# A change to a kernel

A Trainium2 kernel in raw Bass. Each change is traced through the code before it is run; then its result is given, and at the end why.

## The inputs

From the reference program:

~~~python
kernel_name = 'mk_gps_d2_gnn_r32_a1f4c3'
~~~

The reference program's inputs, by name, type and shape:

~~~text
x: float32 [3125, 256]
src: int32 [53125]
dst: int32 [53125]
L0_gnn_eps_down: float32 []
L0_gnn_W1_down: float32 [256, 64]
L0_gnn_lng_down: float32 [64]
L0_gnn_lnb_down: float32 [64]
L0_gnn_W2_down: float32 [64, 256]
L0_gnn_eps_up: float32 []
L0_gnn_W1_up: float32 [256, 64]
L0_gnn_lng_up: float32 [64]
L0_gnn_lnb_up: float32 [64]
L0_gnn_W2_up: float32 [64, 256]
L0_gnn_ln1_g: float32 [256]
L0_gnn_ln1_b: float32 [256]
L0_gnn_ln2_g: float32 [256]
L0_gnn_ln2_b: float32 [256]
L0_gnn_dir_emb: float32 [2, 256]
L0_mix_Wqkv: float32 [768, 256]
L0_mix_ln1_g: float32 [256]
L0_mix_ln1_b: float32 [256]
L0_mix_W1: float32 [256, 256]
L0_mix_b1: float32 [256]
L0_mix_W2: float32 [256, 256]
L0_mix_b2: float32 [256]
L0_mix_ln2_g: float32 [256]
L0_mix_ln2_b: float32 [256]
L0_ffn_gamma: float32 [256]
L0_ffn_beta: float32 [256]
L0_ffn_Wr: float32 [256, 8]
L0_ffn_br: float32 [8]
L0_ffn_W1: float32 [8, 256, 512]
L0_ffn_b1: float32 [8, 512]
L0_ffn_W2: float32 [8, 512, 256]
L0_ffn_b2: float32 [8, 256]
L1_gnn_W1: float32 [256, 256]
L1_gnn_b1: float32 [256]
L1_gnn_W2: float32 [256, 256]
L1_gnn_att_src: float32 [256]
L1_gnn_att_dst: float32 [256]
L1_gnn_b2: float32 [256]
L1_mix_Wq: float32 [256, 256]
L1_mix_Wkv: float32 [512, 256]
L1_mix_Wproj: float32 [256, 256]
L1_mix_bproj: float32 [256]
L1_ffn_gate_w: float32 [256, 16]
L1_ffn_gate_b: float32 [16]
L1_ffn_w1: float32 [16, 256, 512]
L1_ffn_w2: float32 [16, 256, 512]
L1_ffn_w3: float32 [16, 512, 256]
~~~

## The kernel

This version passes the check below. Parts that the changes do not touch are left out, as marked.

~~~python
from contextlib import ExitStack
import concourse.bass as bass
from concourse import mybir
F32 = mybir.dt.float32
F32R = mybir.dt.float32r
BF16 = mybir.dt.bfloat16
F16 = mybir.dt.float16
I32 = mybir.dt.int32
ALU = mybir.AluOpType
ACT = mybir.ActivationFunctionType
AX = mybir.AxisListType
NODES = 3125
# ... lines 13 to 15 left out
ROWS = 125
TILES = NODES // ROWS
GROUP = 5
# ... lines 19 to 34 left out
START = 4
# ... lines 36 to 57 left out
        for sem in self.sems[self.stage % 2][:count]:
# ... lines 59 to 64 left out
    def sb(self, name, shape, dt=F32):
        return self.stack.enter_context(self.nc.sbuf_tensor(f"{self.stage}_{name}", list(shape), dt))
    def ps(self, name, shape=(128, 512), dt=F32):
        return self.stack.enter_context(self.nc.psum_tensor(f"{self.stage}_{name}", list(shape), dt))
    def sem(self, name):
        assert name not in self.signals
        self.signals[name] = self.unused.pop(0)
        return self.signals[name]
# ... lines 73 to 76 left out
def layer_norm_stats(dve, nc, src, stats, mv, var_eps, n):
    for u in range(n):
        nc.vector.bn_stats(stats[:, u, :], src(u))
    dve.drain()
    for u in range(n):
        nc.vector.bn_aggr(mv[:, u, :], stats[:, u, :])
    dve.drain()
    return nc.vector.tensor_scalar(var_eps[:], mv[:, :, 1], LN_EPS, None, ALU.add)
def layer_norm_affine(dve, nc, src, out, mv, std, rstd, std_ready, value, gain, shift):
    for u in range(GROUP):
        nc.vector.scalar_tensor_tensor(out(u), src(u), mv[:, u, 0:1], gain, ALU.subtract, ALU.mult)
# ... lines 88 to 91 left out
        last = nc.vector.scalar_tensor_tensor(out(u), out(u), rstd[:, u:u + 1], shift, ALU.mult, ALU.add)
# ... lines 93 to 115 left out
        last = nc.scalar.activation(dst[:, k, 4 * ROWS:GROWS], banks[2][:, k * ROWS:(k + 1) * ROWS], fn, **more)
# ... lines 117 to 132 left out
    for step in early:
# ... lines 134 to 162 left out
def pair_rows(K, sp, g, sem):
    tiles = slice(g * GROUP, (g + 1) * GROUP)
    view = K.pair[0:2 * NODES].rearrange("(n t p) c -> n p t c", n=2, p=ROWS)
    rows_dma(sp, K.XN[:, tiles, :], view[0, :, tiles, :], sem)
    rows_dma(sp, K.Y[:, tiles, :], view[1, :, tiles, :], sem)
def front(nc, K, stage, w_y, y_width, w_kv, w_q, y_scale, x_from=None, x_landed=None, next_sems=0, edges=None):
    with ExitStack() as st:
# ... lines 170 to 173 left out
        stats, mv = m.sb("stats", (ROWS, GROUP, 6)), m.sb("mv", (ROWS, GROUP, 2))
# ... lines 175 to 235 left out
        def _(dve):
# ... lines 237 to 244 left out
            def statistics(g, b):
                if x_from is not None:
                    dve.wait_ge(x_in[b], (g - b) * 16 + 32 + START)
                elif isinstance(g, int):
                    dve.wait_ge(x_in[b], x_full + START)
                    for part in (K.XN, K.Y):
# ... lines 251 to 254 left out
                layer_norm_stats(dve, nc, lambda u: K.X[:, g * GROUP + u, :], stats, mv, var_eps,
                                 GROUP).then_inc(var_ready, 1)
            def normalise(g, b):
# ... lines 258 to 263 left out
                for u in range(GROUP):
                    last = nc.vector.tensor_scalar(xn[:, u, :], K.X[:, g * GROUP + u, :], mv[:, u, 0:1],
                                                   rstd[:, u:u + 1], ALU.subtract, ALU.mult)
                last.then_inc(xn_ready, 1)
            def group(g, b, then):
                for u in range(GROUP):
# ... lines 270 to 272 left out
                    if y_scale is None:
                        nc.vector.tensor_scalar(K.Y[:, t, 0:y_width], y, 0.0, None, ALU.add).then_inc(y_used, 1)
                    else:
                        nc.vector.tensor_scalar(K.Y[:, t, 0:y_width], y, y_scale[:, bass.ds(t, 1)], None,
# ... lines 277 to 299 left out
                if y_scale is None:
                    split3(dve, nc, K.Y[:, tiles, 0:y_width], y_rest[:],
                           [K.Yp[:, tiles, i * y_width:(i + 1) * y_width] for i in range(3)])
                else:
                    split2(dve, nc, K.Y[:, tiles, 0:y_width],
# ... lines 305 to 325 left out
        def _(pool):
# ... lines 327 to 330 left out
            def add(g, b):
# ... lines 332 to 335 left out
                nc.gpsimd.tensor_tensor(K.X[:, tiles, :], K.X[:, tiles, :], K.Y[:, tiles, :], ALU.add).then_inc(x_added, 1)
# ... lines 337 to 420 left out
class MixDown:
    def __init__(self, nc, stack, D):
        def sb(name, shape):
            return stack.enter_context(nc.sbuf_tensor("md_" + name, list(shape), F32))
# ... lines 425 to 430 left out
        self.eps1 = sb("eps1", (ROWS, 1))
# ... lines 432 to 434 left out
    def load(self, sp, sem):
# ... lines 436 to 445 left out
        sp.dma_start(self.eps1[:], D[gnn + "eps_down"].partition_broadcast(ROWS)).then_inc(sem, 16)
# ... lines 447 to 449 left out
def mix_and_down(nc, K, D):
    W, N = K.md, (TILES + 1) // 2
    WIDE = 2 * ROWS
    with ExitStack() as st:
# ... lines 454 to 459 left out
        hid = [m.sb(f"hid{i}", (ROWS, 2, 64)) for i in range(3)]
# ... lines 461 to 466 left out
        stats, mv = m.sb("stats", (ROWS, 2, 6)), m.sb("mv", (ROWS, 2, 2))
# ... lines 468 to 476 left out
        zh_done, hid_done, hid_t_done, w_done, base_done, row_done, zr_done, g_done, x1_done, xt_done, yy_done, y_done = (
            m.sem(n) for n in ("zh_done", "hid_done", "hid_t_done", "w_done", "base_done", "row_done", "zr_done",
# ... lines 479 to 484 left out
        def live(s):
            return 0 <= s < N
        def tiles(s):
            return 2 * s, min(2, TILES - 2 * s)
# ... lines 489 to 495 left out
        def _(dve):
            v = nc.vector
            v.tensor_scalar(W.eps1[:], W.eps1[:], 1.0, None, ALU.add)
            v.tensor_tensor(crow[:], W.flat[:, 0, :], W.flat[:, 1, :], ALU.add).then_inc(made, 1)
            v.memset(K.Yp[:, :, 192:256], 0.0)
            def moments(s, n, src, which):
                dve.drain()
                for u in range(n):
                    v.bn_stats(stats[:, u, :], src[:, u, :])
                dve.drain()
                for u in range(n):
                    v.bn_aggr(mv[:, u, :], stats[:, u, :])
                dve.drain()
                v.tensor_scalar(neg[which][:, s % 4, 0:n], mv[:, 0:n, 0], -1.0, None, ALU.mult)
                v.tensor_scalar(var[which][:, s % 4, 0:n], mv[:, 0:n, 1], LN_EPS, None,
                                ALU.add).then_inc(var_ready[which], 1)
            def shifts(s, which):
                n = tiles(s)[1]
                dve.wait_ge(rstd_ready[which], s + 1 + START)
                v.tensor_tensor(shift[which][:, s % 4, 0:n], neg[which][:, s % 4, 0:n], rstd[which][:, s % 4, 0:n],
                                ALU.mult).then_inc(shift_ready[which], 1)
# ... lines 517 to 544 left out
            def hidden(s):
                t, n = tiles(s)
                if s >= 3:
                    dve.wait_ge(zh_done, s - 2 + START)
                v.scalar_tensor_tensor(hid[s % 3][:, 0:n, :], K.Y[:, t:t + n, :], W.eps1[:], K.AGG[:, t:t + n, :],
                                       ALU.mult, ALU.add)
# ... lines 551 to 562 left out
            def split(s):
                t, n = tiles(s)
                dve.wait_ge(y_done, s + 1 + START)
                v.tensor_tensor(rest[s % 2][:, 0:n, :], K.Y[:, t:t + n, :], K.Yp[:, t:t + n, 0:64], ALU.subtract)
# ... lines 567 to 571 left out
            for s in range(-3, N + 6):
                if live(s + 3):
                    hidden(s + 3)
# ... lines 575 to 582 left out
                if live(s + 3):
                    moments(s + 3, tiles(s + 3)[1], hid[(s + 3) % 3], HID)
# ... lines 585 to 602 left out
        def _(act):
            def normalise(s, dst, src, which, done):
                act.wait_ge(shift_ready[which], s + 1 + START)
                for u in range(tiles(s)[1]):
                    last = nc.scalar.activation(dst[:, u, :], src[:, u, :], ACT.Identity,
                                                bias=shift[which][:, s % 4, u:u + 1],
                                                scale=rstd[which][:, s % 4, u:u + 1])
# ... lines 610 to 615 left out
            def turned(s, dst, bank, gain, ready, done):
                act.wait_ge(ready, s + 1 + START)
                wide = tiles(s)[1] * ROWS
                for k in range(KC):
                    last = nc.scalar.activation(dst[:, k, 0:wide], bank[:, k * WIDE:k * WIDE + wide], ACT.Identity,
                                                bias=W.tall[:, gain + 1, k:k + 1], scale=W.tall[:, gain, k:k + 1])
# ... lines 622 to 626 left out
            def gelu(s):
# ... lines 628 to 631 left out
                for h in range(KC):
                    last = nc.scalar.activation(ht[s % 2][:, h, 0:wide], ps_h[:, h * WIDE:h * WIDE + wide], ACT.Gelu,
                                                bias=W.b1[:, h:h + 1])
# ... lines 635 to 639 left out
            def hidden(s):
                if s >= 2:
                    act.wait_ge(hid_done, s - 1 + START)
                normalise(s, zh[s % 2], hid[s % 3], HID, zh_done)
            def hidden_turned(s):
                wide = tiles(s)[1] * ROWS
                act.wait_ge(hid_done, s + 1 + START)
                if s >= 2:
                    act.wait_ge(w_done, s - 1 + START)
                nc.scalar.activation(hid_t[s % 2][:, 0:wide], ps_s[0:64, 0:wide], ACT.Relu, bias=W.thin[:, 1:2],
                                     scale=W.thin[:, 0:1]).then_inc(hid_t_done, 1)
# ... lines 651 to 659 left out
            def narrow(s):
# ... lines 661 to 664 left out
                nc.scalar.activation(K.Y[:, t:t + n, :], y, ACT.Copy).then_inc(y_done, 1)
            for s in range(-3, N + 6):
                if live(s - 4):
                    rows_turned(s - 4)
                if live(s + 1):
                    hidden(s + 1)
# ... lines 671 to 685 left out
        def _(pool):
# ... lines 687 to 689 left out
            def wide(n, s):
                return W.wide[:, n, :].unsqueeze(1).broadcast_to([ROWS, tiles(s)[1], C])
            def root(s, which):
                n = tiles(s)[1]
                pool.wait_ge(var_ready[which], s + 1 + START)
                p.tensor_tensor(rstd[which][:, s % 4, 0:n], var[which][:, s % 4, 0:n], half[:, 0:n],
                                ALU.pow).then_inc(rstd_ready[which], 1)
# ... lines 697 to 742 left out
        def _(pe):
# ... lines 744 to 753 left out
            def turn(s, bank, src, ready, used, done):
# ... lines 755 to 757 left out
                for k in range(KC):
                    for u in range(tiles(s)[1]):
                        last = nc.tensor.transpose(bank[:, k * WIDE + u * ROWS:k * WIDE + (u + 1) * ROWS],
                                                   src[:, u, k * 128:(k + 1) * 128], K.ident_f[0:ROWS, 0:ROWS])
                last.then_inc(done, 1)
            def up(s):
# ... lines 764 to 767 left out
                for h in range(KC):
                    for k in range(KC):
                        last = nc.tensor.matmul(ps_h[:, h * WIDE:h * WIDE + wide], W.w1[:, k, h * 128:(h + 1) * 128],
                                                x1t[s % 2][:, k, 0:wide], start=(k == 0), stop=(k == KC - 1))
                last.then_inc(h_done, 1)
            def out(s):
# ... lines 774 to 776 left out
                for u in range(tiles(s)[1]):
                    bank = ps_o[0:ROWS, u * C:(u + 1) * C]
                    nc.tensor.matmul(bank, K.ones[0:1, 0:ROWS], crow[:], start=True, stop=False)
                    for k in range(KC):
                        last = nc.tensor.matmul(bank, ht[s % 2][:, k, u * ROWS:(u + 1) * ROWS], W.w2[:, k, :],
                                                start=False, stop=(k == KC - 1))
                last.then_inc(o_done, 1)
            def hidden(s):
                pe.wait_ge(zh_done, s + 1 + START)
                if s >= 1:
                    pe.wait_ge(hid_t_done, s + START)
                if s >= 6:
                    pe.wait_ge(y_done, s - 5 + START)
                for u in range(tiles(s)[1]):
                    last = nc.tensor.transpose(ps_s[0:64, u * ROWS:(u + 1) * ROWS], zh[s % 2][:, u, :],
                                               K.ident_f[0:ROWS, 0:ROWS])
                last.then_inc(hid_done, 1)
            def rows(s):
# ... lines 795 to 797 left out
                for u in range(tiles(s)[1]):
                    last = nc.tensor.matmul(ps_w[0:ROWS, u * C:(u + 1) * C], hid_t[s % 2][:, u * ROWS:(u + 1) * ROWS],
                                            W.wg[:], start=True, stop=True)
                last.then_inc(w_done, 1)
            def narrow(s):
# ... lines 803 to 806 left out
                for u in range(tiles(s)[1]):
                    for k in range(KC):
                        last = nc.tensor.matmul(ps_s[0:ROWS, 256 + u * 64:256 + (u + 1) * 64],
                                                xt[s % 2][:, k, u * ROWS:(u + 1) * ROWS], W.wy[:, k, :],
# ... lines 811 to 813 left out
            for s in range(-3, N + 6):
# ... lines 815 to 828 left out
                if live(s + 2):
                    hidden(s + 2)
class Edges:
    def __init__(self, nc, stack, banks):
        def sb(name, shape, dt=F32):
            return stack.enter_context(nc.sbuf_tensor("edges_" + name, list(shape), dt))
# ... lines 835 to 938 left out
def build_adjacency(nc, K, D):
    with ExitStack() as st:
        m = Memory(nc, st, "adj", K.banks)
        E = K.edges
# ... lines 943 to 997 left out
        def _(pool):
            K.banks.arm(pool, MIX_SEMS)
            def sums(t, b, i):
# ... lines 1001 to 1005 left out
                nc.gpsimd.tensor_tensor(K.AGG[:, t, :], two_parts[b][:], parts[b][:, 128:192], ALU.add)
# ... lines 1007 to 1168 left out
class GinUp:
    LOADS = 9
    def __init__(self, nc, stack, D):
        def sb(name, shape):
            return stack.enter_context(nc.sbuf_tensor("gu_" + name, list(shape), F32))
        self.D = D
        self.w2, self.eps1 = sb("w2", (64, C)), sb("eps1", (ROWS, 1))
        self.thin, self.wide = sb("thin", (64, 2)), sb("wide", (ROWS, 2, C))
        self.extra = sb("extra", (ROWS, 3, C))
    def load(self, sp, sem):
# ... lines 1179 to 1183 left out
        sp.dma_start(self.eps1[:], D[g + "eps_up"].partition_broadcast(ROWS)).then_inc(sem, 16)
        for n, name in enumerate(("lng_up", "lnb_up")):
            sp.dma_start(self.thin[:, n:n + 1], D[g + name + "_cols"]).then_inc(sem, 16)
        sp.dma_start(self.wide[:, 0, :], D[g + "ln2_g"].partition_broadcast(ROWS)).then_inc(sem, 16)
        sp.dma_start(self.wide[:, 1, :], D[g + "ln2_b"].partition_broadcast(ROWS)).then_inc(sem, 16)
def gin_up(nc, K):
    cuts = [(a, min(a + 500, NODES)) for a in range(0, NODES, 500)]
    W = K.gu
    with ExitStack() as st:
        m = Memory(nc, st, "up", K.banks)
        adj_t = K.adj_in + [K.QT[0:ROWS, i // 2, :].bitcast(BF16)[:, (i % 2) * NODES:(i % 2 + 1) * NODES] for i in range(4)]
        agg_t = m.sb("agg_t", (128, NODES))
        ps = [m.ps(f"ps{i}") for i in range(7)]
        arrived = [m.sem(f"in{i}") for i in range(8)]
        used, summed, moved, turned, w_in = (m.sem(n) for n in ("used", "summed", "moved", "turned", "w_in"))
        block = m.block()
        @block.gpsimd
        def _(pool):
            K.banks.arm(pool, SETTLE_SEMS)
        @block.sync
        def _(sp):
            def load(t):
                rows_dma(sp, adj_t[t % 8], K.adj_t[t:t + 1].rearrange("t p n -> (t p) n"), arrived[t % 8])
            for t in range(4, 8):
                load(t)
            W.load(sp, w_in)
            for t in range(8, TILES):
                sp.wait_ge(used, t - 7 + START)
                load(t)
            for c in range(8):
                sp.wait_ge(arrived[c], ((TILES + 7 - c) // 8 - (c < 4)) * 32 + START)
            sp.wait_ge(w_in, W.LOADS * 16 + START)
        @block.tensor
        def _(pe):
            def tile(t):
                pe.wait_ge(arrived[t % 8], (t // 8 + (t % 8 >= 4)) * 32 + START)
                for half in range(2):
                    for n, (a, z) in enumerate(cuts):
                        last = nc.tensor.matmul(ps[n][:, 0:z - a], K.Yp[:, t, half * 128:half * 128 + 128],
                                                adj_t[t % 8][:, a:z], start=(t == 0 and half == 0),
                                                stop=(t == TILES - 1 and half == 1))
                        if t == TILES - 1 and half == 1:
                            last.then_inc(summed, 1)
                if t < TILES - 1:
                    last.then_inc(used, 1)
            for t in range(TILES):
                tile(t)
            for t in range(TILES):
                pe.wait_ge(moved, ((t + 1) * ROWS + 499) // 500 + START)
                last = nc.tensor.transpose(ps[t // 4][0:ROWS, (t % 4) * 128:(t % 4) * 128 + 128],
                                           agg_t[:, t * ROWS:(t + 1) * ROWS], K.ident_f[:])
                if t % 4 == 3 or t == TILES - 1:
                    last.then_inc(turned, 1)
        @block.scalar
        def _(act):
            for i, (a, z) in enumerate(cuts):
                act.wait_ge(summed, i + 1 + START)
                nc.scalar.activation(agg_t[:, a:z], ps[i][:, 0:z - a], ACT.Copy).then_inc(moved, 1)
        @block.vector
        def _(dve):
            v = nc.vector
            dve.wait_ge(w_in, W.LOADS * 16 + START)
            v.tensor_scalar(W.eps1[:], W.eps1[:], 1.0, None, ALU.add)
# ... lines 1247 to 1252 stand in the diff
                    v.tensor_tensor(dst[:, tiles, :], dst[:, tiles, :],
                                    W.extra[:, n, :].unsqueeze(1).broadcast_to([ROWS, GROUP, C]), ALU.add)
            for i in range(7):
                n = min(4, TILES - 4 * i)
                dve.wait_ge(turned, i + 1 + START)
                v.tensor_reduce(K.AGG[:, 4 * i:4 * i + n, :],
                                ps[i][0:ROWS, 0:n * 128].rearrange("p (t i f) -> p t f i", i=2, f=64),
                                AX.X, ALU.add)
class Experts:
    def __init__(self, layer):
        self.layer = layer
        self.n = 8 if layer == 0 else 16
        self.slot_tiles = (2 * NODES + self.n * 127) // 128
        assert self.slot_tiles % 8 == 0
        self.hidden = 512
        self.ring = 8
        self.parts = 4 if layer == 0 else 3
        self.up_width = KC * self.hidden + (self.hidden // 128 if layer == 0 else 0)
        self.down_width = self.hidden // 128 * C + (C if layer == 0 else 0)
    def keep(self, stack, sb):
        self.ups = [sb(stack, f"up{self.layer}_{i}", (128, self.ring, self.up_width)) for i in range(1 + self.layer)]
        self.downs = sb(stack, f"down{self.layer}", (128, self.ring, self.down_width))
    def load(self, sp, D, e, place, sem):
        names = ("L0_ffn_W1",) if self.layer == 0 else ("L1_ffn_w1", "L1_ffn_w2")
        wide = KC * self.hidden
        for ups, name in zip(self.ups, names):
            sp.dma_start(ups[:, place, 0:wide].rearrange("p (k h) -> p k h", k=KC),
                         D[name][e].rearrange("(k p) h -> p k h", p=128)).then_inc(sem, 16)
        tall = self.hidden // 128 * C
        sp.dma_start(self.downs[:, place, 0:tall].rearrange("p (k h) -> p k h", h=C),
                     D["L0_ffn_W2" if self.layer == 0 else "L1_ffn_w3"][e].rearrange("(k p) h -> p k h", p=128)).then_inc(sem, 16)
        if self.layer == 0:
            sp.dma_start(self.ups[0][:, place, wide:], D["L0_ffn_b1"][e]).then_inc(sem, 16)
            sp.dma_start(self.downs[:, place, tall:], D["L0_ffn_b2"][e].partition_broadcast(128)).then_inc(sem, 16)
class Slots:
    def __init__(self, nc, m, K, X, banks, hots):
        self.nc, self.K, self.X = nc, K, X
        E, S = X.n, X.slot_tiles
        self.pick = m.sb("pick", (ROWS, TILES, 2, E))
        self.gate = m.sb("gate", (ROWS, TILES, 2))
        self.both = m.sb("both", (ROWS, TILES, E))
        self.below = m.sb("below", (ROWS, ROWS))
        self.keep, self.total, self.run = (m.sb(n, (ROWS, E, TILES)) for n in ("keep", "total", "run"))
        self.base, self.base_i = m.sb("base", (ROWS, 4, E)), m.sb("base_i", (ROWS, E), I32)
        self.place, self.picked = m.sb("place", (ROWS, TILES, E)), m.sb("picked", (ROWS, TILES, 2, E))
        self.slot_f, self.slot = m.sb("slot_f", (ROWS, TILES, 2)), m.sb("slot", (ROWS, TILES * 2), I32)
        self.tile_no = m.sb("tile_no", (ROWS, S))
        self.passed, self.owner = m.sb("passed", (1, S, E)), m.sb("owner", (1, S))
        self.turn = m.sb("turn", (1, 3, S))
        self.part_i, self.part = m.sb("part_i", (ROWS, 2, TILES * 2), I32), m.sb("part", (ROWS, 2, TILES * 2))
        self.node = m.sb("node", (ROWS, TILES, 2))
        self.spare = m.sb("spare", (128, 1))
        self.place_f = m.sb("place_f", (128, 4, S))
        self.hot, self.low_hot, self.high_hot = hots
        self.ps_p, self.ps_s, self.ps_r = banks
        self.picks_ready, self.counted, self.made, self.filled, self.hot_ready, self.hot_used, self.rows_found = (
            m.sem(n) for n in ("picks_ready", "counted", "made", "filled", "hot_ready", "hot_used", "rows_found"))
    def number(self, pool):
        nc, X, L0 = self.nc, self.X, self.X.layer == 0
        nc.gpsimd.memset(self.below[:], 1.0).then_inc(self.filled, 1)
        pool.wait_ge(self.filled, 1 + START)
        nc.gpsimd.affine_select(out=self.below[:], in_=self.below[:], compare_op=ALU.is_gt, fill=0.0,
                                base=0, pattern=[[1, ROWS]], channel_multiplier=-1)
# ... lines 1316 to 1321 left out
    def count(self, pe):
        nc, K, X = self.nc, self.K, self.X
        E, S = X.n, X.slot_tiles
# ... lines 1325 to 1340 left out
        nc, K, X, L0 = self.nc, self.K, self.X, self.X.layer == 0
# ... lines 1342 to 1394 left out
            v.tensor_copy(K.place[:, 0:X.slot_tiles], turn[:, 2, :])
        for n in range(2):
            v.tensor_tensor(picked[:, :, n, :], pick[:, :, n, :], place[:], ALU.mult)
        dve.drain()
        v.tensor_reduce(slot_f[:], picked[:], AX.X, ALU.add)
        dve.drain()
        v.tensor_copy(slot[:], slot_f[:].rearrange("p t n -> p (t n)"))
        dve.drain()
        v.tensor_scalar(part_i[:, 0, :], slot[:], 7, None, ALU.arith_shift_right)
        v.tensor_scalar(part_i[:, 1, :], slot[:], 127, None, ALU.bitwise_and)
        dve.drain()
        v.tensor_copy(part[:], part_i[:])
        dve.drain()
        wide_low, wide_high = [ROWS, GROUP * 2, 128], [ROWS, GROUP * 2, X.slot_tiles]
        def hots(g, b, i):
            at = bass.ds(g * (GROUP * 2), GROUP * 2)
            tiles = bass.ds(g * GROUP, GROUP)
            v.tensor_tensor(hot[:], K.number_f[0:ROWS, 0:X.slot_tiles].unsqueeze(1).broadcast_to(wide_high),
                            part[:, 0, at].unsqueeze(2).broadcast_to(wide_high), ALU.is_equal)
            if not isinstance(g, int) or g >= 2:
                dve.wait_ge(self.hot_used, g - 1 + START)
            v.tensor_tensor(low_hot[b][:], K.number_f[0:ROWS, :].unsqueeze(1).broadcast_to(wide_low),
                            part[:, 1, at].unsqueeze(2).broadcast_to(wide_low), ALU.is_equal)
            dve.drain()
            for n, what in enumerate((node, gate)):
                last = v.tensor_tensor(high_hot[b][:, :, n, :], hot[:],
                                       what[:, tiles, :].rearrange("p t n -> p (t n)").unsqueeze(2).broadcast_to(wide_high),
                                       ALU.mult)
            last.then_inc(self.hot_ready, 1)
            dve.drain()
        hots(0, 0, 0)
        hots(1, 1, 0)
        with dve.Fori(1, GROUPS // 2) as i:
            hots(i * 2, 0, i)
            hots(i * 2 + 1, 1, i)
        hots(GROUPS - 1, 0, GROUPS // 2)
        dve.wait_ge(self.rows_found, 1 + START)
        at, empty, to, from_ = (place_f[:, i, :] for i in range(4))
        found = ps_r[:, 0:2 * X.slot_tiles].rearrange("p (n s) -> p n s", n=2)
        v.tensor_scalar(at, found[:, 0, :], -1.0, 0.0, ALU.add, ALU.max)
        v.tensor_scalar(empty, found[:, 0, :], 0.0, spare[:], ALU.is_equal, ALU.mult)
        if L0:
            v.tensor_scalar(from_, found[:, 0, :], float(NODES + 1), -float(NODES), ALU.is_ge, ALU.mult)
        v.tensor_copy(K.slot_gate[:, 0:X.slot_tiles], found[:, 1, :])
        dve.drain()
        v.tensor_tensor(to, at, empty, ALU.add)
        if L0:
            v.tensor_tensor(from_, from_, at, ALU.add)
        dve.drain()
        v.tensor_copy(K.slot_src[:, 0:X.slot_tiles], from_ if L0 else at)
        v.tensor_copy(K.slot_dst[:, 0:X.slot_tiles], to)
def hot_buffers(m, X):
    S = X.slot_tiles
    return (m.sb("hot", (ROWS, GROUP * 2, S)), [m.sb(f"low_hot{i}", (ROWS, GROUP * 2, 128)) for i in range(2)],
            [m.sb(f"high_hot{i}", (ROWS, GROUP * 2, 2, S)) for i in range(2)])
def settle(nc, K, D, X):
    W, E, N = K.gu, X.n, (TILES + 1) // 2
    WIDE = 2 * ROWS
    with ExitStack() as st:
        m = Memory(nc, st, "settle", K.banks)
        wr, bias = m.sb("wr", (128, KC, E)), m.sb("bias", (ROWS, E))
        hid, row, zr, z = ([m.sb(f"{n}{i}", (ROWS, 2, w)) for i in range(3)]
                           for n, w in (("hid", 64), ("row", C), ("zr", C), ("z", C)))
# ... lines 1458 to 1464 stand in the diff
        logit = m.sb("logit", (ROWS, TILES, E))
        top, top_at = m.sb("top", (ROWS, TILES, 8)), m.sb("top_at", (ROWS, TILES, 8), mybir.dt.uint32)
        at_f = m.sb("at_f", (ROWS, TILES, 8))
        gap, grown, denom = (m.sb(n, (ROWS, TILES)) for n in ("gap", "grown", "denom"))
        ps_h = m.ps("ps_h")
        ps_w, ps_t = ([m.ps(f"{n}{i}") for i in range(2)] for n in ("ps_w", "ps_t"))
        counts, found = m.ps("counts"), m.ps("found")
        ps_l = [m.ps("ps_l"), found]
        room = K.XN[:].rearrange("p t c -> p (t c)")
        H, S = GROUP * 2, X.slot_tiles
        def part_of_room(at, width):
            return room[:, at:at + H * width].rearrange("p (n w) -> p n w", n=H)
        lows = [part_of_room(i * H * 128, 128) for i in range(2)]
        highs = [part_of_room(2 * H * 128 + i * H * 2 * S, 2 * S).rearrange("p n (k s) -> p n k s", k=2)
                 for i in range(2)]
        hot = part_of_room(2 * H * 128 + 2 * H * 2 * S, S)
        slots = Slots(nc, m, K, X, (counts[:, 0:TILES * E], counts[:, TILES * E:2 * TILES * E], found),
                      (hot, lows, highs))
        w_in, weights_in, cols_in = (m.sem(n) for n in ("w_in", "weights_in", "cols_in"))
        stored = [m.sem(f"stored{i}") for i in range(3)]
        zh_done, turned, hid_t_done, w_done, w_used, zr_done, scaled, added, z_done, t_done, xt_done, l_done, l_used = (
            m.sem(n) for n in ("zh_done", "turned", "hid_t_done", "w_done", "w_used", "zr_done", "scaled", "added",
# ... lines 1487 to 1492 stand in the diff
        def live(s):
            return 0 <= s < N
        def tiles(s):
            return 2 * s, min(2, TILES - 2 * s)
        @block.sync
        def _(sp):
            sp.dma_start(wr[:], D["L0_ffn_Wr"].rearrange("(k p) o -> p k o", p=128)).then_inc(w_in, 16)
            sp.dma_start(bias[:], D["L0_ffn_br"].partition_broadcast(ROWS)).then_inc(w_in, 16)
            for n, name in enumerate(("gamma", "beta")):
                sp.dma_start(K.ffn_cols[:, n, :], D[f"L0_ffn_{name}_cols"]).then_inc(cols_in, 16)
            for e in range(X.ring):
                X.load(sp, D, e, e, weights_in)
            for s in range(N):
                t, n = tiles(s)
                sp.wait_ge(z_done, s + 1 + START)
                rows_dma(sp, K.rows_dram[t:t + n].rearrange("t p c -> p t c"), z[s % 3][:, 0:n, :], stored[s % 3])
            sp.wait_ge(w_in, 32 + START)
            sp.wait_ge(cols_in, 32 + START)
            sp.wait_ge(weights_in, X.ring * X.parts * 16 + START)
            for i in range(3):
                sp.wait_ge(stored[i], (N + 2 - i) // 3 * 32 + START)
        @block.vector
        def _(dve):
            v = nc.vector
# ... lines 1517 to 1534 stand in the diff
                if s >= 3:
                    dve.wait_ge(zr_done, s - 2 + START)
                dve.wait_ge(w_done, s + 1 + START)
                v.tensor_tensor(row[s % 3][:, 0:n, :], ps_w[s % 2][0:ROWS, 0:n * C].rearrange("p (u c) -> p u c", c=C),
                                K.X1[:, t:t + n, :], ALU.add).then_inc(w_used, 1)
                dve.drain()
                v.tensor_scalar(row[s % 3][:, 0:n, :], row[s % 3][:, 0:n, :], 0.0, None, ALU.max)
                dve.drain()
                return moments(s, step, lambda u: row[s % 3][:, u, :], ROW)
            def sums(s, step):
                t = tiles(s)[0]
                dve.wait_ge(added, s + 1 + START)
                dve.drain()
                return moments(s, step, lambda u: K.X[:, t + u, :], OUT)
            def choose(s):
                t, n = tiles(s)
                dve.wait_ge(l_done, s + 1 + START)
                v.tensor_tensor(logit[:, t:t + n, :], ps_l[s % 2][0:ROWS, 0:n * E].rearrange("p (u e) -> p u e", e=E),
                                bias[:].unsqueeze(1).broadcast_to([ROWS, n, E]), ALU.add).then_inc(l_used, 1)
                dve.drain()
                for u in range(t, t + n):
                    v.max(top[:, u, :], logit[:, u, :])
                dve.drain()
                for u in range(t, t + n):
                    v.max_index(top_at[:, u, :], top[:, u, :], logit[:, u, :])
            def shifts(step):
                at = step % 4
                if live(step - 4):
                    dve.wait_ge(zh_done, step - 3 + START)
                if live(step - 7):
                    dve.wait_ge(zr_done, step - 6 + START)
                if live(step - 10):
                    dve.wait_ge(z_done, step - 9 + START)
                dve.wait_ge(std_ready, step + 1 + START)
                v.reciprocal(rstd[:, at], std[:, at])
                dve.drain()
                v.scalar_tensor_tensor(shift[:, at], mv[:, at, :, :, 0], -1.0, rstd[:, at], ALU.mult,
                                       ALU.mult).then_inc(shift_ready, 1)
            v.memset(mv[:], 0.0)
            dve.drain()
            dve.wait_ge(w_in, 32 + START)
            for s in range(N + 10):
                if live(s):
                    last = hidden(s, s)
                if live(s - 9):
                    choose(s - 9)
                if 1 <= s <= STEPS:
                    shifts(s - 1)
                if live(s - 3):
                    last = rows(s - 3, s)
                if live(s - 6):
                    last = sums(s - 6, s)
                if s < STEPS:
                    last.then_inc(mv_ready, 1)
            dve.drain()
            v.tensor_tensor(gap[:], top[:, :, 1], top[:, :, 0], ALU.subtract).then_inc(gap_ready, 1)
            v.tensor_copy(at_f[:], top_at[:])
            dve.drain()
            for n in range(2):
                v.tensor_tensor(slots.pick[:, :, n, :], K.number_f[0:ROWS, 0:E].unsqueeze(1).broadcast_to([ROWS, TILES, E]),
                                at_f[:, :, n:n + 1].broadcast_to([ROWS, TILES, E]), ALU.is_equal)
            dve.wait_ge(grown_ready, 1 + START)
            v.tensor_scalar(denom[:], grown[:], 1.0, None, ALU.add)
# ... lines 1598 to 1604 left out
        def _(act):
            def normalise(s, step, dst, src, which, done):
                act.wait_ge(shift_ready, step + START)
                for u in range(tiles(s)[1]):
                    last = nc.scalar.activation(dst[:, u, :], src(u), ACT.Identity,
                                                bias=shift[:, (step - 1) % 4, which, u:u + 1],
                                                scale=rstd[:, (step - 1) % 4, which, u:u + 1])
                last.then_inc(done, 1)
            def hidden_turned(s):
                wide = tiles(s)[1] * ROWS
                act.wait_ge(turned, s + 1 + START)
                if s >= 2:
                    act.wait_ge(w_done, s - 1 + START)
                nc.scalar.activation(hid_t[s % 2][:, 0:wide], ps_h[0:64, 0:wide], ACT.Relu, bias=W.thin[:, 1:2],
                                     scale=W.thin[:, 0:1]).then_inc(hid_t_done, 1)
            def turned_rows(s):
                wide = tiles(s)[1] * ROWS
                act.wait_ge(t_done, s + 1 + START)
                if s >= 2:
                    act.wait_ge(l_done, s - 1 + START)
                for k in range(KC):
                    last = nc.scalar.activation(xt[s % 2][:, k, 0:wide], ps_t[s % 2][:, k * WIDE:k * WIDE + wide],
                                                ACT.Identity, bias=K.ffn_cols[:, 1, k:k + 1],
                                                scale=K.ffn_cols[:, 0, k:k + 1])
                last.then_inc(xt_done, 1)
            def hidden(s, step):
                if s >= 2:
                    act.wait_ge(turned, s - 1 + START)
                normalise(s, step, zh[s % 2], lambda u: hid[s % 3][:, u, :], HID, zh_done)
            def rows(s, step):
                if s >= 3:
                    act.wait_ge(added, s - 2 + START)
                normalise(s, step, zr[s % 3], lambda u: row[s % 3][:, u, :], ROW, zr_done)
            def out(s, step):
                if s >= 3:
                    act.wait_ge(t_done, s - 2 + START)
                    act.wait_ge(stored[s % 3], s // 3 * 32 + START)
                t = tiles(s)[0]
                normalise(s, step, z[s % 3], lambda u: K.X[:, t + u, :], OUT, z_done)
            def roots(step):
                at = step % 4
                act.wait_ge(mv_ready, step + 1 + START)
                nc.scalar.activation(std[:, at, OUT, :], mv[:, at, OUT, :, 1], ACT.Sqrt, bias=guards[:, 1:2],
                                     scale=1.0 + LN_EPS)
                nc.scalar.activation(std[:, at, HID:OUT, :], mv[:, at, HID:OUT, :, 1], ACT.Sqrt,
                                     bias=guards[:, 0:1]).then_inc(std_ready, 1)
            act.wait_ge(cols_in, 32 + START)
            act.wait_ge(guards_made, 1 + START)
            for s in range(N + 9):
                if 1 <= s <= STEPS:
                    roots(s - 1)
                if s == STEPS + 1:
                    nc.scalar.activation(grown[:, 0:1], guards[:, 0:1], ACT.Exp)
                if live(s - 2):
                    hidden_turned(s - 2)
                if live(s - 8):
                    turned_rows(s - 8)
                if live(s - 1):
                    hidden(s - 1, s)
                if live(s - 4):
                    rows(s - 4, s)
                if live(s - 7):
                    out(s - 7, s)
            act.wait_ge(gap_ready, 1 + START)
            nc.scalar.activation(grown[:], gap[:], ACT.Exp).then_inc(grown_ready, 1)
        @block.gpsimd
        def _(pool):
# ... lines 1672 to 1677 stand in the diff
                p.tensor_tensor(zr[s % 3][:, 0:n, :], zr[s % 3][:, 0:n, :],
                                W.wide[:, 0, :].unsqueeze(1).broadcast_to([ROWS, n, C]), ALU.mult).then_inc(scaled, 1)
            def add(s):
# ... lines 1681 to 1687 stand in the diff
                if s == 8:
                    slots.number(pool)
                    K.banks.arm(pool, EXPERTS_SEMS)
        @block.tensor
        def _(pe):
            def turn(s):
                pe.wait_ge(zh_done, s + 1 + START)
                if s >= 1:
                    pe.wait_ge(hid_t_done, s + START)
                for u in range(tiles(s)[1]):
                    last = nc.tensor.transpose(ps_h[0:64, u * ROWS:(u + 1) * ROWS], zh[s % 2][:, u, :],
                                               K.ident_f[0:ROWS, 0:ROWS])
                last.then_inc(turned, 1)
            def rows(s):
                t, n = tiles(s)
                pe.wait_ge(hid_t_done, s + 1 + START)
                if s >= 2:
                    pe.wait_ge(w_used, s - 1 + START)
                for u in range(n):
                    last = nc.tensor.matmul(ps_w[s % 2][0:ROWS, u * C:(u + 1) * C],
                                            hid_t[s % 2][:, u * ROWS:(u + 1) * ROWS], W.w2[:], start=True, stop=True)
                last.then_inc(w_done, 1)
            def turn_rows(s):
                pe.wait_ge(z_done, s + 1 + START)
                if s >= 2:
                    pe.wait_ge(xt_done, s - 1 + START)
                for k in range(KC):
                    for u in range(tiles(s)[1]):
                        last = nc.tensor.transpose(ps_t[s % 2][:, k * WIDE + u * ROWS:k * WIDE + (u + 1) * ROWS],
                                                   z[s % 3][:, u, k * 128:(k + 1) * 128], K.ident_f[0:ROWS, 0:ROWS])
                last.then_inc(t_done, 1)
            def logits(s):
                n = tiles(s)[1]
                pe.wait_ge(xt_done, s + 1 + START)
                if s >= 2:
                    pe.wait_ge(l_used, s - 1 + START)
                for u in range(n):
                    for k in range(KC):
                        last = nc.tensor.matmul(ps_l[s % 2][0:ROWS, u * E:(u + 1) * E],
                                                xt[s % 2][:, k, u * ROWS:(u + 1) * ROWS], wr[:, k, :],
                                                start=(k == 0), stop=(k == KC - 1))
                last.then_inc(l_done, 1)
            pe.wait_ge(w_in, 32 + START)
            for s in range(N + 9):
                if live(s - 2):
                    rows(s - 2)
                if live(s - 8):
                    logits(s - 8)
                if live(s - 1):
                    turn(s - 1)
                if live(s - 7):
                    turn_rows(s - 7)
            slots.count(pe)
def route(nc, K, D, X, sums):
    E = X.n
    with ExitStack() as st:
        m = Memory(nc, st, "route1", K.banks)
        wr = m.sb("wr", (128, KC, E))
        bias = m.sb("bias", (ROWS, E))
        stats, mv = m.sb("stats", (ROWS, GROUP, 6)), m.sb("mv", (ROWS, GROUP, 2))
        var_eps, std, rstd = (m.sb(n, (ROWS, GROUP)) for n in ("var_eps", "std", "rstd"))
        row = [m.sb(f"row{i}", (ROWS, GROUP, C)) for i in range(2)]
        xt = [m.sb(f"xt{i}", (128, KC, GROWS)) for i in range(2)]
# ... lines 1751 to 1792 left out
        def _(dve):
            v = nc.vector
            def prepare(g):
                layer_norm_stats(dve, nc, lambda u: K.X[:, g * GROUP + u, :], stats, mv, var_eps,
# ... lines 1797 to 1803 left out
                for u in range(GROUP):
                    last = v.tensor_scalar(row[g % 2][:, u, :], K.X[:, g * GROUP + u, :], mv[:, u, 0:1],
# ... lines 1806 to 1892 left out
def experts(nc, K, D, X, sums, next_sems, landed_x=None):
    L0, H = X.layer == 0, X.hidden
    HB = H // 128
    with ExitStack() as st:
# ... lines 1897 to 1902 left out
        hid = [m.sb(f"hid{i}", (128, HB * 128)) for i in range(2)]
# ... lines 1904 to 1966 left out
        def _(pe):
# ... lines 1968 to 1984 left out
            def down(t, r):
# ... lines 1986 to 1990 left out
                for h in range(HB):
                    last = nc.tensor.matmul(ps_o[b][:, 0:C], hid[b][:, h * 128:(h + 1) * 128],
# ... lines 1993 to 2006 left out
        def _(act):
# ... lines 2008 to 2012 left out
            def activate(t, r):
                b = r % 2
                act.wait_ge(h_done, t + 1 + START)
                if L0:
                    if not isinstance(t, int) or t >= 2:
                        act.wait_ge(o_done, t - 1 + START)
                    for h in range(HB):
                        last = nc.scalar.activation(hid[b][:, h * 128:(h + 1) * 128], ps_h[b][0][:, h * 128:(h + 1) * 128],
# ... lines 2021 to 2050 left out
        def _(dve):
# ... lines 2052 to 2064 left out
            def product(t, r):
                b = r % 2
                if not L0:
# ... lines 2068 to 2070 left out
                    nc.vector.tensor_tensor(hid[b][:], gate[b][:], ps_h[b][1][:], ALU.mult).then_inc(hid_ready, 1)
# ... lines 2072 to 2108 left out
def middle(nc, K, D):
    half = 13
    PIECES = 5
    with ExitStack() as st:
# ... lines 2113 to 2133 left out
        def live(t):
            return 0 <= t < TILES
# ... lines 2136 to 2269 left out
        def _(dve):
# ... lines 2271 to 2302 left out
            for i in range(TILES + 2):
                n, y = i - 1, i - 2
                if live(n):
                    dve.wait_ge(summed, n + 1 + START)
                    v.tensor_tensor(acc[:], ps_g[n % 2][0:ROWS, 0:C], K.Y[:, n, :], ALU.add)
# ... lines 2308 to 2310 left out
                if live(y):
                    dve.wait_ge(y_done, y + 1 + START)
                    v.tensor_scalar(K.Y[:, y, :], ps_y[0:ROWS, 0:C], 0.0, None, ALU.add)
# ... lines 2314 to 2331 left out
def gat(nc, K, D):
    quads = [(a, min(a + 4, TILES)) for a in range(0, TILES, 4)]
    NQ = len(quads)
    with ExitStack() as st:
# ... lines 2336 to 2479 left out
        def _(pe):
            def tile(t, b, i):
# ... lines 2482 to 2489 left out
                for n, (a, z) in enumerate(quads):
                    pe.wait_ge(t_read, t * NQ + n + 1 + START)
                    for s in range(a, z):
                        last = nc.tensor.matmul(ps_o[b][0:ROWS, 0:C], prob_t[:, s * ROWS:(s + 1) * ROWS],
                                                K.Y[:, s, :], start=(s == 0), stop=(s == TILES - 1))
# ... lines 2495 to 2498 left out
def program(nc, D, result):
    X0, X1 = Experts(0), Experts(1)
    slots = 128 * max(X0.slot_tiles, X1.slot_tiles)
    K = Kept()
    K.D = D
    K.adj = nc.dram_tensor("adjacency", (TILES, ROWS, TILES * ROWS), BF16).ap()
    K.adj_t = nc.dram_tensor("adjacency_t", (TILES, ROWS, NODES), BF16).ap()
    K.rows_dram = nc.dram_tensor("expert_rows", (TILES, ROWS, C), F32).ap()
    K.pair = nc.dram_tensor("pair", (2 * NODES + 128, C), F32).ap()
    K.banks = Banks(nc)
    for n, X in enumerate((X0, X1)):
        X.rows_in, X.scattered = K.banks.zero[12 * n:12 * n + 8], K.banks.zero[12 * n + 8:12 * n + 12]
    with ExitStack() as all_:
        def sb(stack, name, shape, dt=F32):
            return stack.enter_context(nc.sbuf_tensor(name, list(shape), dt))
        K.X = sb(all_, "X", (ROWS, TILES, C))
        K.ident_f, K.ident_b = sb(all_, "ident_f", (128, 128)), sb(all_, "ident_b", (128, 128), BF16)
        K.number_row, K.number_f = sb(all_, "number_row", (128, 128), F16), sb(all_, "number_f", (128, 128))
        K.zeros, K.ones = sb(all_, "zeros", (1, 512)), sb(all_, "ones", (128, 128))
        K.DEG, K.DINV, K.AT_DST = (sb(all_, n, (ROWS, TILES)) for n in ("DEG", "DINV", "AT_DST"))
        K.slot_gate = sb(all_, "slot_gate", (128, slots // 128))
        K.slot_src, K.slot_dst = (sb(all_, n, (128, slots // 128), I32) for n in ("slot_src", "slot_dst"))
        K.place, K.loads, K.ends = (sb(all_, n, (1, 64), I32) for n in ("place", "loads", "ends"))
        K.kv = sb(all_, "kv", (128, KC, KVW))
        constants(nc, K)
        K.ffn_cols = sb(all_, "ffn_cols", (128, 2, KC))
        with ExitStack() as layer:
            K.XN, K.Y = sb(layer, "XN", (ROWS, TILES, C)), sb(layer, "Y", (ROWS, TILES, C))
            whole = K.Y
            with ExitStack() as first:
                K.Y, K.AGG = whole[:, :, 0:64], whole[:, :, 64:128]
# ... lines 2530 to 2546 left out
                K.Y = whole
# ... lines 2548 to 2563 left out
def lay_out(inputs):
# ... lines 2565 to 2582 left out
    src, dst = a.pop("src"), a.pop("dst")
    for name, e in (("src", src), ("dst", dst)):
# ... lines 2585 to 2603 left out
~~~

## The check

Each version is built for the chip and then run in the instruction-level simulator with its race detector on. The run must end, and the outputs must be finite and agree with the reference within bounds. A version can fail by a data race, a semaphore race, a deadlock, NaN or inf, wrong values, a read of memory that it has not written, or a refusal by the build. The simulator fills memory that was never written with NaN and refuses most reads of bytes that still belong to an earlier tile.

## Change 1, to the kernel above

~~~diff
--- before.py
+++ after.py
@@ -1247,6 +1247,7 @@
             v.tensor_tensor(W.extra[:, 0, :], W.extra[:, 0, :], W.extra[:, 1, :], ALU.add)
             v.tensor_tensor(W.extra[:, 2, :], W.extra[:, 2, :], W.wide[:, 1, :], ALU.add)
             dve.drain()
+            v.tensor_scalar(K.Y, K.Y, W.eps1[:], None, ALU.mult)
             for g in range(GROUPS):
                 tiles = slice(g * GROUP, (g + 1) * GROUP)
                 for dst, n in ((K.X1, 0), (K.X, 2)):
@@ -1458,7 +1459,7 @@
         zh = [m.sb(f"zh{i}", (ROWS, 2, 64)) for i in range(2)]
         hid_t = [m.sb(f"hid_t{i}", (64, WIDE)) for i in range(2)]
         xt = [m.sb(f"xt{i}", (128, KC, WIDE)) for i in range(2)]
-        stats = m.sb("stats", (ROWS, 2, 6))
+        stats = m.sb("stats", (ROWS, 2, 3, 2, 6))
         mv = m.sb("mv", (ROWS, 4, 3, 2, 2))
         std, rstd, shift = (m.sb(n, (ROWS, 4, 3, 2)) for n in ("std", "rstd", "shift"))
         guards = m.sb("guards", (ROWS, 2))
@@ -1487,6 +1488,7 @@
                                "z_done", "t_done", "xt_done", "l_done", "l_used"))
         gap_ready, grown_ready, guards_made = m.sem("gap_ready"), m.sem("grown_ready"), m.sem("guards_made")
         mv_ready, std_ready, shift_ready = (m.sem(n) for n in ("mv_ready", "std_ready", "shift_ready"))
+        hid_done = m.sem("hid_done")
         block = m.block()
         HID, ROW, OUT = range(3)
         STEPS = N + 6
@@ -1517,18 +1519,13 @@
             def moments(s, step, src, which):
                 n = tiles(s)[1]
                 for u in range(n):
-                    v.bn_stats(stats[:, u, :], src(u))
+                    v.bn_stats(stats[:, step % 2, which, u, :], src(u))
                 dve.drain()
                 for u in range(n):
-                    last = v.bn_aggr(mv[:, step % 4, which, u, :], stats[:, u, :])
+                    last = v.bn_aggr(mv[:, step % 4, which, u, :], stats[:, step % 2, which, u, :])
                 return last
             def hidden(s, step):
-                t, n = tiles(s)
-                if s >= 3:
-                    dve.wait_ge(zh_done, s - 2 + START)
-                v.scalar_tensor_tensor(hid[s % 3][:, 0:n, :], K.Y[:, t:t + n, 0:64], W.eps1[:], K.AGG[:, t:t + n, :],
-                                       ALU.mult, ALU.add)
-                dve.drain()
+                dve.wait_ge(hid_done, s + 1 + START)
                 return moments(s, step, lambda u: hid[s % 3][:, u, :], HID)
             def rows(s, step):
                 t, n = tiles(s)
@@ -1672,6 +1669,12 @@
             p = nc.gpsimd
             p.memset(guards[:, 0:1], LN_EPS)
             p.memset(guards[:, 1:2], LN_EPS * LN_EPS).then_inc(guards_made, 1)
+            def hidden(s):
+                t, n = tiles(s)
+                if s >= 3:
+                    pool.wait_ge(zh_done, s - 2 + START)
+                p.tensor_tensor(hid[s % 3][:, 0:n, :], K.Y[:, t:t + n, 0:64], K.AGG[:, t:t + n, :],
+                                ALU.add).then_inc(hid_done, 1)
             def gain(s):
                 n = tiles(s)[1]
                 pool.wait_ge(zr_done, s + 1 + START)
@@ -1681,7 +1684,10 @@
                 t, n = tiles(s)
                 pool.wait_ge(scaled, s + 1 + START)
                 p.tensor_tensor(K.X[:, t:t + n, :], K.X[:, t:t + n, :], zr[s % 3][:, 0:n, :], ALU.add).then_inc(added, 1)
+            hidden(0)
             for s in range(N + 9):
+                if live(s + 1):
+                    hidden(s + 1)
                 if live(s - 5):
                     gain(s - 5)
                     add(s - 5)
~~~

### Trace

1. The diff, hunk by hunk.
 - gin_up, DVE: adds an in-place `tensor_scalar` over `K.Y` by `W.eps1`, after a drain.
 - settle: `stats` goes from (ROWS, 2, 6) to (ROWS, 2, 3, 2, 6).
 - settle: new semaphore `hid_done`, taken last.
 - settle DVE: `moments` indexes `stats[:, step % 2, which, u, :]`. `hidden` loses its `zh_done` wait, its `scalar_tensor_tensor` and a drain, and gains a wait on `hid_done`.
 - settle Pool: new `hidden(s)` writes `hid[s % 3]` from `K.Y` and `K.AGG`.
 - settle Pool loop: `hidden(0)` before it, `hidden(s + 1)` for s = 0..11 inside it.

2. The scaling in gin_up. `W.eps1` is loaded under `w_in`; DVE waits `W.LOADS * 16 + START`, then adds 1.0 to it. `dve.drain()` stands directly before the new line. The Trainium skill's page on the Vector engine warns that a `[P,1]` operand written just before on the same engine is read stale unless something separates the two. Here the `extra` additions and the drain separate them, so the scalar read is 1 + eps. It is an fp32 [125, 1] operand starting at partition 0, as Y does, which is legal.

3. Which object is `K.Y` there? `K.Y, K.AGG = whole[:, :, 0:64], whole[:, :, 64:128]` makes it a 64-wide view, and `K.Y = whole` comes later, at the same indentation. The calls between are left out. With the view, the new instruction touches 25 × 64 elements per partition, and the bare name is already an access pattern. With the whole tensor it would also read columns 128 and up, whose writers are not shown. The printed lines do not place gin_up after the reassignment, so this stays a residual risk and not a finding.

4. Does scaling Y disturb another reader in gin_up? PE reads `K.Yp`, `adj_t` and `agg_t`; ACT reads PSUM and writes `agg_t`. `tensor_reduce` writes `K.AGG`, bytes 256..511 of each 1024-byte row, while Y is bytes 0..255. The next DVE instructions change `K.X1` and `K.X`. No overlap. `Yp` holds the unscaled Y the aggregation needs and is not recomputed.

5. Values. Before: Y × (1+eps) + AGG. After: Y scaled in fp32 and stored, then added on Pool. Y is scaled once, since gin_up's line is outside the `for g` loop, and DVE `hidden` no longer multiplies. The sum is the same up to rounding.

6. Does Pool in settle see the finished Y and AGG? Both are written by DVE in gin_up's block, and Pool's `hidden(0)` has no wait of its own. The block exit code is not printed. Settle already relies on that boundary across engines: PE writes settle's PSUM banks, taken in a new Memory after gin_up's seven `ps` were read by ACT and DVE, and its first wait is only on `w_in`. ACT's `W.thin` and Pool's `W.wide` reads have no wait of their own on the DMA in settle either, but they come behind DVE's increments there, and DVE waited for `w_in` in gin_up, so they do not rest on the boundary. Pool therefore meets the same boundary as PE's writes; the code of the boundary itself remains unseen.

7. Pool operands. `hid[s % 3]`, `K.Y` and `K.AGG` are all SBUF fp32 on 125 partitions, with shape [125, n, 64]. For s = 12, n = min(2, 25 − 24) = 1, tile 24. No PSUM is touched. Each Q7 core works on its own 16 partitions, so there is no cross-core read.

8. RAW on `hid`. Pool increments `hid_done` once per s, on the producing instruction. DVE `hidden(0)` waits 1+4 = 5, `hidden(6)` waits 11, `hidden(12)` waits 17; 13 increments give 17. Only Pool increments it. ACT reads `hid` in `normalise` after `shift_ready`, which follows DVE's `mv_ready` and ACT's `std_ready`, hence follows DVE's `hid_done` wait. Both readers are ordered.

9. WAR on `hid`, three buffers. Pool `hidden(3)` overwrites `hid[0]` and waits `zh_done` ≥ 1+4, ACT's read for s = 0. Is DVE's `bn_stats` of s = 0 also finished? ACT `hidden(0, 1)` waited `shift_ready` ≥ 5; that comes from `shifts(0)`, after `std_ready`, after `mv_ready`, whose `bn_aggr` is behind the drain that follows `bn_stats`. For s = 12 the wait is 10+4, meaning s = 9 done. Closed for both readers.

10. Removed waits and drain. DVE lost `zh_done` ≥ s−2. Could `shifts` have leaned on it for `rstd` and `shift` slots? It has its own `zh_done` ≥ step−3, `zr_done` ≥ step−6 and `z_done` ≥ step−9. The removed drain protected the `hid` write, now covered by `hid_done`, and incidentally the single `stats` buffer. That second part needs a trace.

11. `stats` slots. Step 6 ends with OUT: `bn_aggr` reads `stats[0, OUT]`. Step 7 `hidden` starts `bn_stats` with no drain into `stats[1, HID]`: other bytes. Step 8 writes `stats[0, HID]`, last read at step 6; step 7's drains lie between. `rows` and `sums` have their own `which`. Steps 0 to 2 have only HID: step 1 writes slot 1 while slot 0 may be in flight, and step 2 reuses slot 0 after step 1's drain. The drain inside `moments` still orders `bn_stats` before `bn_aggr`.

12. `mv` slots. Step s+4 reuses slot s; `shifts(s)` ran at step s+1 after `std_ready`, so ACT had read it. DVE's own read in `shifts` is followed by many drains. `last` still names the latest `bn_aggr`, so `mv_ready` gets one increment for each of steps 0..18.

13. Is there a cycle? Pool at loop s = k−1 has finished gain and add up to k−7, then needs `zh_done` of k−3. ACT does that at step k−2, needing `shifts(k-3)` from DVE step k−2. DVE step k−2 first needs `hid_done` of k−2, issued by Pool at loop k−3. Start: Pool issues 0, 1, 2 with no wait; `hidden(3)` at s = 2 needs ACT step 1, needing DVE step 1, needing hid 1. Middle, k = 8: Pool needs zh 5 and zr 1, from ACT steps 6 and 5. Last, k = 12: zh 9 from ACT step 10, and zr 5 from ACT step 9. PE's `turn` and `rows` depend only on earlier steps. `slots.number` at s = 8 runs after `hidden(9)`, and its printed wait is on its own `filled`. All dependences point backwards.

14. Semaphore count. Settle took 7 (slots) + 3 + 3 + 13 + 3 + 3 = 32; now 33. `K.banks.arm(pool, SETTLE_SEMS)` in gin_up prepares only the first `count` of the set, and `hid_done` is popped last. Is SETTLE_SEMS at least 33? The constant and the rest of Memory are left out and the diff does not alter them. At 32, the new semaphore would be unprepared and the wait for 5 could stall, or an unseen check could refuse. No printed line shows it; open.

15. Space: `stats` grows from 48 to 288 bytes per partition, which is small.

16. Weighing. The traced hazards close. The riskiest new access is Pool's write of `hid[s % 3]` against DVE's and ACT's reads, closed by `pool.wait_ge(zh_done, s - 2 + START)` and `dve.wait_ge(hid_done, s + 1 + START)`. What remains is unseen: the prepared semaphore count first, then the width of `K.Y` in gin_up. The forecast is a pass.

Verdict before the run: it passes the check (chance of passing: 75 in 100).

### Result

The version passed the check. It also gave the right result on a Trainium2 chip.

## Why change 1 passed

A near version failed with a data race:

~~~text
RaceCondition: Single-core race (core 0)
WRITE(settle_stats) without proper synchronization with prior op READ(settle_stats) which is DVE instruction #1640, but this WRITE is only synchronized with DVE instructions through #1639.
Prior Instruction I-6333 : DVE BNStatsAggregate out=[dt.float32@settle_mv_set:[[48, 125], [1, 2]]] in=[dt.float32@settle_stats_set:[[12, 125], [1, 6]]] 
Current Instruction I-6336 : DVE BNStats wait:S[signal232]>=6 out=[dt.float32@settle_stats_set:[[12, 125], [1, 6]]] in=[dt.float32@settle_hid1_set:[[128, 125], [1, 64]]] 
~~~

From that version to this one:

~~~diff
--- before.py
+++ after.py
@@ -1460,5 +1460,5 @@
         hid_t = [m.sb(f"hid_t{i}", (64, WIDE)) for i in range(2)]
         xt = [m.sb(f"xt{i}", (128, KC, WIDE)) for i in range(2)]
-        stats = m.sb("stats", (ROWS, 2, 6))
+        stats = m.sb("stats", (ROWS, 2, 3, 2, 6))
         mv = m.sb("mv", (ROWS, 4, 3, 2, 2))
         std, rstd, shift = (m.sb(n, (ROWS, 4, 3, 2)) for n in ("std", "rstd", "shift"))
@@ -1520,8 +1520,8 @@
                 n = tiles(s)[1]
                 for u in range(n):
-                    v.bn_stats(stats[:, u, :], src(u))
+                    v.bn_stats(stats[:, step % 2, which, u, :], src(u))
                 dve.drain()
                 for u in range(n):
-                    last = v.bn_aggr(mv[:, step % 4, which, u, :], stats[:, u, :])
+                    last = v.bn_aggr(mv[:, step % 4, which, u, :], stats[:, step % 2, which, u, :])
                 return last
             def hidden(s, step):
~~~

The easiest thing to break was the scratch buffer `stats`. Moving the hidden sum to Pool removed DVE's `scalar_tensor_tensor` and the `dve.drain()` after it. At step 1 `hidden(1, 1)` therefore comes straight after step 0's `bn_aggr`, with only a wait on Pool's `hid_done` between them. That semaphore says nothing about whether DVE's own aggregate has finished reading.

The near version shows this. Its `BNStats` waits `S[signal232]>=6`, which is s + 1 + START for s = 1, and reads `hid1`. It writes 6 elements of a `stats` row that is 12 elements long, the old shape (ROWS, 2, 6). The message says that this write is synchronized only through DVE #1639, while the read is #1640, a `BNStatsAggregate`. That is likely step 0's aggregate of the same u; the offset is not printed.

In this version `stats[:, step % 2, which, u, :]` sends step 1 to slot 1. Step 2 returns to slot 0, but step 1's `dve.drain()` inside `moments` lies between. Later steps alternate the same way.

The deciding rule comes from the message: queue order on DVE does not order a write after an earlier read. The previous passing kernel kept the single buffer safe through the removed drain. Pool's writes of `hid` are covered by the `zh_done` and `hid_done` waits.

The trace in hindsight. The forecast was right. Steps 10 and 11 decided it: they saw that the removed drain had protected `stats`, and closed the gap by slots. Step 16 still named `hid` as the riskiest access, although the near version failed on `stats`.

Step 13 is false in "PE's `turn` and `rows` depend only on earlier steps": at PE step s, `turn(s - 1)` needs the `zh_done` that ACT gives in its own step s, and `rows(s - 2)` the `hid_t_done` of ACT step s. ACT's `hidden_turned(s - 2)` needs `turned` from PE step s - 1, so no cycle follows.

Step 6 offers PE's PSUM writes as a case that rests on the block boundary because PE's first wait is only on `w_in`. That example does not support the point: PE's first PSUM write in settle is `turn(0)`, which also waits for `zh_done`, and so for ACT and DVE work inside settle.

Steps 3, 6 and 14 rested on left-out lines: the width of `K.Y`, the block boundary, and whether the prepared semaphores suffice for 33. The pass shows that none of them fails here.

To carry over. When an instruction and its drain move to another engine, check which scratch buffers that drain also protected between a read and the next write on the old engine, beyond the buffer the new semaphore covers.
